# A change to a kernel

A Trainium2 kernel in raw Bass. Each change is traced through the code before it is run; then its result is given, and at the end why.

## The inputs

From the reference program:

~~~python
kernel_name = 'mk_dlrm_tower_d1_rec_r8_9a555a'
~~~

The reference program's inputs, by name, type and shape:

~~~text
r_dense_x: float32 [512, 128]
ids: int32 [512, 26]
tbl_0: float32 [125000, 128]
tbl_1: float32 [1000, 128]
tbl_2: float32 [12500, 128]
tbl_3: float32 [12500, 128]
tbl_4: float32 [1250, 128]
tbl_5: float32 [1000, 128]
tbl_6: float32 [1250, 128]
tbl_7: float32 [12500, 128]
tbl_8: float32 [1000, 128]
tbl_9: float32 [1000, 128]
tbl_10: float32 [1000, 128]
tbl_11: float32 [1250, 128]
tbl_12: float32 [1000, 128]
tbl_13: float32 [1000, 128]
tbl_14: float32 [1000, 128]
tbl_15: float32 [12500, 128]
tbl_16: float32 [1000, 128]
tbl_17: float32 [12500, 128]
tbl_18: float32 [1250, 128]
tbl_19: float32 [1000, 128]
tbl_20: float32 [1250, 128]
tbl_21: float32 [12500, 128]
tbl_22: float32 [12500, 128]
tbl_23: float32 [1250, 128]
tbl_24: float32 [1250, 128]
tbl_25: float32 [1000, 128]
W_top1: float32 [479, 512]
b_top1: float32 [512]
W_top2: float32 [512, 256]
b_top2: float32 [256]
W_top3: float32 [256, 1]
~~~

## The kernel

This version passes the check below.

~~~python
from contextlib import ExitStack
import concourse.bass as bass
from concourse import mybir
P = 128
B = 512
D = 128
NTAB = 26
F = NTAB + 1
DENSE = NTAB
PAIRS = F * (F - 1) // 2
N1, N2 = 512, 256
TILES = B // P
S = 32
SLOTS = P // S
FJ = F - 1
GW = SLOTS * FJ
GM = (SLOTS - 1) * S + FJ
QB = 4
GB = S // QB
BANK = 512
ZC = 3
ZK = PAIRS // ZC
C1, C2 = N1 // P, N2 // P
LOOKUP = [1, 5, 8, 9, 10, 12, 13, 14]
NL = len(LOOKUP)
EARLY = 3
FULL = NL - 1
LATER_T = 2
VOC = 1000
VC = 8
VK = VOC // VC
VM = VK // 16 * 16
ACHUNKS = [2] * (FULL - 1) + [3, 2]
ABEFORE = [sum(ACHUNKS[:_k]) for _k in range(NL + 1)]
VD = 3
RAW = 3
WARM = (4, 15)
ROWB = 3
GATHER = [f for f in range(NTAB) if f not in LOOKUP[:FULL]]
NGA = len(GATHER)
GROUPS = [([DENSE] + GATHER)[_n:min(_n + 4, NGA)] for _n in range(0, NGA, 4)]
GROUPS += [GATHER[-1:]]
NG = len(GROUPS)
def group_of(t, g):
    return [f for f in GROUPS[g] if t < LATER_T or f not in LOOKUP]
def first_tile(k):
    return 0 if k < FULL else LATER_T
AFTER_TABLE = [[] if _k == 0 else [_k - 1] for _k in range(FULL)] + [[]]
BEFORE = sum(AFTER_TABLE, [])[-1] + 1
LATER = list(range(BEFORE, 2 * NG))
LATER_BANKS = [GB * (_k + 1) // (len(LATER) + 1) for _k in range(len(LATER))]
assert NG <= BEFORE
AHEAD = 2
def features_up_to(c):
    return next(n for n in range(F) if n * (2 * F - n - 1) // 2 >= (c + 1) * ZK)
APACK = features_up_to(0)
APACK_MORE = 4
PPACK = 6
DPACK = F - 1 - APACK - APACK_MORE - PPACK
def runs(group):
    out = []
    for k, f in enumerate(group):
        if out and out[-1][1] + out[-1][2] == f:
            out[-1][2] += 1
        else:
            out.append([k, f, 1])
    return out
def build(nc, dense, ids, tables, W1, b1, W2, b2, W3, y):
    fp32 = mybir.dt.float32
    fp32r = mybir.dt.float32r
    u32 = mybir.dt.uint32
    i32 = mybir.dt.int32
    ALU = mybir.AluOpType
    ACT = mybir.ActivationFunctionType
    with ExitStack() as ctx:
        def sb(name, shape, dt=fp32):
            return ctx.enter_context(nc.sbuf_tensor(name, shape, dt))
        def ps(name, shape):
            return ctx.enter_context(nc.psum_tensor(name, shape, fp32))
        def sem(name):
            return ctx.enter_context(nc.semaphore(name))
        ids_sb = sb("ids_sb", [P, TILES, NTAB], i32)
        ids_r = sb("ids_r", [P, TILES, NTAB], fp32r)
        idsT = sb("idsT", [NTAB, B], fp32r)
        rows = sb("rows", [P, ROWB, NGA, D])
        dense_sb = sb("dense_sb", [P, TILES, D])
        ident = sb("ident", [P, P])
        ident_r = sb("ident_r", [P, P], fp32r)
        vnr_i = sb("vnr_i", [P, VC], i32)
        vnr = sb("vnr", [P, VC])
        table_raw = sb("table_raw", [VK, RAW, VC, D])
        table_hi = sb("table_hi", [VK, 2, VC, D], fp32r)
        table_lo = sb("table_lo", [VK, 2, VC, D], fp32r)
        onehot = sb("onehot", [VK, 2, VC, B], fp32r)
        featT = sb("featT", [P, TILES, S, SLOTS, S])
        denseT = sb("denseT", [P, TILES, P])
        gram = sb("gram", [P, 2, FJ, S])
        gramT = sb("gramT", [P, FJ, S])
        away = sb("away", [VK, ACHUNKS[FULL - 1] + ACHUNKS[NL - 1], B])
        z = sb("z", [P, 2, PAIRS])
        zT = sb("zT", [ZK, ZC, 2, P])
        w1z = sb("w1z", [ZK, ZC, N1])
        w1d = sb("w1d", [D, N1])
        w2 = sb("w2", [P, C1, N2])
        w3 = sb("w3", [P, C2])
        b1c = sb("b1c", [P, C1])
        b2c = sb("b2c", [P, C2])
        h1T = sb("h1T", [P, 2, C1, P])
        h2T = sb("h2T", [P, 2, C2, P])
        y_row = sb("y_row", [1, P, TILES])
        ps_tp = [ps(f"ps_tp{i}", [P, 4, P]) for i in range(2)]
        ps_gram = [ps(f"ps_gram{i}", [P, BANK]) for i in range(2)]
        ps_z = ps("ps_z", [P, BANK // P, P])
        ps_h1 = [ps(f"ps_h1{i}", [P, TILES, P]) for i in range(2)]
        last_z = [ps_tp[0][0:ZK, 0, :], ps_z[0:ZK, 1, :], ps_gram[0][0:ZK, 0:P]]
        ps_h2 = [ps("ps_h2", [P, BANK // P, P])] * (TILES - 1) + [ps_tp[1]]
        table_bank = [ps_gram[k % 2] for k in range(FULL)] + [ps_h2[0][:, :, :].rearrange("d t p -> d (t p)")]
        ids_in = sem("ids_in")
        dense_in = sem("dense_in")
        w1_in = sem("w1_in")
        w2_in = sem("w2_in")
        small_in = sem("small_in")
        raw_in = [sem(f"raw_in_{i}") for i in range(RAW)]
        ident_zero = sem("ident_zero")
        ident_ready = sem("ident_ready")
        vnr_ready = sem("vnr_ready")
        rows_in = [[sem(f"rows_in_{t}_{g}") for g in range(NG)] for t in range(TILES)]
        pad_ready = sem("pad_ready")
        rim_ready = sem("rim_ready")
        consts_ready = sem("consts_ready")
        hi_done = sem("hi_done")
        lo_done = sem("lo_done")
        ids_bc = sem("ids_bc")
        idsT_done = sem("idsT_done")
        idsT_ready = sem("idsT_ready")
        onehot_dve = sem("onehot_dve")
        away_done = sem("away_done")
        warm_done = sem("warm_done")
        onehot_act = sem("onehot_act")
        table_done = sem("table_done")
        table_used = sem("table_used")
        group_done = sem("group_done")
        group_used = sem("group_used")
        gram_done = sem("gram_done")
        gram_act = sem("gram_act")
        gram_dve = sem("gram_dve")
        gramT_done = sem("gramT_done")
        z_done = sem("z_done")
        z_pool = sem("z_pool")
        z_act = sem("z_act")
        ztp_done = sem("ztp_done")
        zT_done = sem("zT_done")
        ztp_last = sem("ztp_last")
        zT_first = sem("zT_first")
        h1_done = sem("h1_done")
        h1_relu = sem("h1_relu")
        h2_done = sem("h2_done")
        h2_relu = sem("h2_relu")
        y_done = sem("y_done")
        y_copied = sem("y_copied")
        y_out = sem("y_out")
        block = ctx.enter_context(nc.Block())
        @block.sync
        def _(sp):
            def load_table(k):
                src = tables[LOOKUP[k]].rearrange("(k c) d -> k c d", c=VC)
                if k >= RAW:
                    sp.wait_ge(hi_done, k - RAW + 1)
                    sp.wait_ge(lo_done, k - RAW + 1)
                sp.dma_start(table_raw[0:VM, k % RAW], src[0:VM]).then_inc(raw_in[k % RAW], 16)
                sp.dma_start(table_raw[VM:VK, k % RAW], src[VM:VK]).then_inc(raw_in[k % RAW], 16)
            sp.dma_start(ids_sb[:, :, :], ids.rearrange("(p t) f -> p t f", t=TILES)).then_inc(ids_in, 16)
            for k in range(RAW):
                load_table(k)
            sp.dma_start(dense_sb[:, :, :], dense.rearrange("(p t) d -> p t d", t=TILES)).then_inc(dense_in, 16)
            for k in range(RAW, NL):
                load_table(k)
            sp.dma_start(w1z[:, :, :], W1[0:PAIRS, :].rearrange("(c k) n -> k c n", c=ZC)).then_inc(w1_in, 16)
            sp.dma_start(w1d[:, :], W1[PAIRS:PAIRS + D, :]).then_inc(w1_in, 16)
            sp.dma_start(w2[:, :, :], W2.rearrange("(c p) n -> p c n", p=P)).then_inc(w2_in, 16)
            with nc.allow_non_contiguous_dma(reason="three short vectors laid along the partitions"):
                sp.dma_start(b1c[:, :], b1.rearrange("(c p) -> p c", p=P)).then_inc(small_in, 16)
                sp.dma_start(b2c[:, :], b2.rearrange("(c p) -> p c", p=P)).then_inc(small_in, 16)
                sp.dma_start(w3[:, :], W3.rearrange("(c p) o -> p (c o)", p=P)).then_inc(small_in, 16)
            sp.wait_ge(y_copied, TILES)
            sp.dma_start(y.rearrange("(a b) o -> a (b o)", a=1), y_row[:, :, :].rearrange("a p t -> a (p t)")
                         ).then_inc(y_out, 16)
            sp.wait_ge(y_out, 16)
        @block.gpsimd
        def _(pool):
            nc.gpsimd.memset(ident[:, :], 0.0).then_inc(ident_zero, 1)
            nc.gpsimd.iota(vnr_i[:, :], pattern=[[1, VC]], base=0, channel_multiplier=VC).then_inc(vnr_ready, 1)
            pool.wait_ge(ident_zero, 1)
            nc.gpsimd.affine_select(out=ident[:, :], in_=ident[:, :], compare_op=ALU.not_equal, fill=1.0,
                                    base=0, pattern=[[-1, P]], channel_multiplier=1).then_inc(ident_ready, 1)
            pool.wait_ge(ident_ready, 1)
            nc.gpsimd.memset(gram[P - S:P, :, :, :], 0.0).then_inc(rim_ready, 1)
            pool.wait_ge(ids_in, 16)
            group_nr = {f: g for g, group in enumerate(GROUPS) for f in group}
            for t in range(TILES):
                if t >= ROWB:
                    pool.wait_ge(group_done, NG * (t - ROWB + 1))
                for n, f in enumerate(GATHER):
                    if f not in group_of(t, group_nr[f]):
                        continue
                    pool.indirect_dma_start(
                        out=rows[:, t % ROWB, n, :], out_offset=None, in_=tables[f],
                        in_offset=bass.IndirectOffsetOnAxis(ap=ids_sb[:, t, f:f + 1].bitcast(u32), axis=0),
                    ).then_inc(rows_in[t][group_nr[f]], 16)
            t = TILES - 1
            pool.wait_ge(gramT_done, 2 * (t + 1))
            pool.wait_ge(ztp_done, t - 1)
            for j in range(F - 1 - PPACK, F - 1):
                at = j * (2 * F - j - 1) // 2
                nc.gpsimd.tensor_copy(z[:, t % 2, at:at + F - 1 - j], gramT[:, j, j:FJ]).then_inc(z_pool, 1)
        @block.tensor
        def _(pe):
            def keep_busy(count):
                for _ in range(count):
                    nc.tensor.matmul(ps_z[:, :, :], ident_r[:, :],
                                     ident_r[:, :].rearrange("k (o p) -> k o p", o=1).broadcast_to([P, BANK // P, P]),
                                     start=True, stop=True)
            def broadcast_ids(k):
                f = LOOKUP[k]
                t = first_tile(k)
                if k < EARLY:
                    for t in range(TILES):
                        last = nc.tensor.matmul(ps_h1[k % 2][:, t, :], ids_r[:, t, f:f + 1].broadcast_to([P, P]),
                                                ident_r[:, :], start=True, stop=True)
                else:
                    pe.wait_ge(idsT_ready, 1)
                    last = nc.tensor.matmul(ps_h1[k % 2][0:VK, t:TILES, :].rearrange("k t p -> k (t p)"),
                                            ident_r[0:NTAB, f:f + 1].broadcast_to([NTAB, VK]), idsT[:, t * P:B],
                                            start=True, stop=True)
                last.then_inc(ids_bc, 1)
            def lookup(k):
                if 2 <= k < FULL:
                    pe.wait_ge(table_used, k - 1)
                at = first_tile(k) * P
                pe.wait_ge(hi_done, k + 1)
                pe.wait_ge(lo_done, k + 1)
                for c in range(VC):
                    if c in (0, VD):
                        pe.wait_ge(onehot_dve, 2 * k + c // VD + 1)
                    if c == VD and k + 2 < NL:
                        pe.wait_ge(away_done, ABEFORE[max(k, 1) + 1])
                        broadcast_ids(k + 2)
                    if c >= VC - ACHUNKS[k]:
                        pe.wait_ge(onehot_act, ABEFORE[k + 1] - VC + c + 1)
                    for part in (table_hi, table_lo):
                        last = nc.tensor.matmul(table_bank[k][:, at:B], part[:, k % 2, c, :], onehot[:, k % 2, c, at:B],
                                                start=c == 0 and part is table_hi,
                                                stop=c == VC - 1 and part is table_lo)
                last.then_inc(table_done, 1)
            def transpose_group(n):
                t, g = n // NG, n % NG
                if n >= 2:
                    pe.wait_ge(group_used, n - 1)
                pe.wait_ge(rows_in[t][g], 16 * len([f for f in group_of(t, g) if f != DENSE]))
                for k, f in enumerate(group_of(t, g)):
                    if f == DENSE and t == 0:
                        pe.wait_ge(dense_in, 16)
                    src = dense_sb[:, t, :] if f == DENSE else rows[:, t % ROWB, GATHER.index(f), :]
                    last = nc.tensor.transpose(ps_tp[n % 2][:, k, :], src, ident[:, :])
                last.then_inc(group_done, 1)
            def gram_banks(t, banks):
                if banks[0] == 0:
                    pe.wait_ge(group_used, NG * (t + 1))
                    pe.wait_ge(table_used, FULL if t < LATER_T else NL)
                    if t == 0:
                        pe.wait_ge(pad_ready, 2)
                for g in banks:
                    n = t * GB + g
                    if n >= 2:
                        pe.wait_ge(gram_act, n - 1)
                        pe.wait_ge(gram_dve, n - 1)
                    for k in range(QB):
                        q = g * QB + k
                        last = nc.tensor.matmul(ps_gram[n % 2][0:GM, k * GW:(k + 1) * GW],
                                                featT[:, t, q, :, :].rearrange("d s f -> d (s f)")[:, 1:1 + GM],
                                                featT[:, t, q, :, 0:FJ], start=True, stop=True)
                    last.then_inc(gram_done, 1)
            def transpose_z(t):
                pe.wait_ge(z_done, (F - 1) * (t + 1))
                if t >= 1:
                    pe.wait_ge(zT_done, t)
                for c in range(ZC):
                    last = nc.tensor.transpose(ps_z[0:ZK, c, :], z[:, t % 2, c * ZK:(c + 1) * ZK], ident[:, :])
                last.then_inc(ztp_done, 1)
            def transpose_last_z(c):
                t = TILES - 1
                pe.wait_ge(z_act, APACK if c == 0 else APACK + APACK_MORE)
                if c >= 1:
                    packed = features_up_to(c) - APACK - APACK_MORE
                    pe.wait_ge(z_done, (F - 1) * t + min(packed, DPACK))
                    pe.wait_ge(zT_done, t)
                if c == ZC - 1:
                    pe.wait_ge(z_pool, PPACK)
                nc.tensor.transpose(last_z[c], z[:, t % 2, c * ZK:(c + 1) * ZK], ident[:, :]).then_inc(ztp_last, 1)
            def layer1_last_pairs(c):
                t = TILES - 1
                if c == 0:
                    pe.wait_ge(zT_first, 1)
                else:
                    pe.wait_ge(zT_done, t + c)
                for half in range(2):
                    for n in range(C1 // 2):
                        m = slice((half * C1 // 2 + n) * P, (half * C1 // 2 + n + 1) * P)
                        last = nc.tensor.matmul(ps_h1[half][:, n, :], w1z[:, c, m], zT[:, c, t % 2, :],
                                                start=False, stop=n == C1 // 2 - 1 and c == ZC - 1)
                    if c == ZC - 1:
                        last.then_inc(h1_done, 1)
            def layer1_dense(t, half):
                if t == 0:
                    pe.wait_ge(w1_in, 32)
                else:
                    pe.wait_ge(h1_relu, C1 * (t - 1) + C1 // 2 * (half + 1))
                for n in range(C1 // 2):
                    m = slice((half * C1 // 2 + n) * P, (half * C1 // 2 + n + 1) * P)
                    nc.tensor.matmul(ps_h1[half][:, n, :], w1d[:, m], denseT[:, t, :], start=n == 0, stop=False)
            def layer1(t, half):
                layer1_dense(t, half)
                pe.wait_ge(zT_done, t + 1)
                for n in range(C1 // 2):
                    m = slice((half * C1 // 2 + n) * P, (half * C1 // 2 + n + 1) * P)
                    for c in range(ZC):
                        last = nc.tensor.matmul(ps_h1[half][:, n, :], w1z[:, c, m], zT[:, c, t % 2, :],
                                                start=False, stop=n == C1 // 2 - 1 and c == ZC - 1)
                last.then_inc(h1_done, 1)
            def layer2(t, chunks=range(C1)):
                if t == 0:
                    pe.wait_ge(w2_in, 16)
                elif t < TILES - 1 and chunks[0] == 0:
                    pe.wait_ge(y_copied, t)
                for c in chunks:
                    pe.wait_ge(h1_relu, C1 * t + c + 1)
                    for n in range(C2):
                        last = nc.tensor.matmul(ps_h2[t][:, n, :], w2[:, c, n * P:(n + 1) * P], h1T[:, t % 2, c, :],
                                                start=c == 0 and n == 0, stop=c == C1 - 1 and n == C2 - 1)
                if chunks[-1] == C1 - 1:
                    last.then_inc(h2_done, 1)
            def layer3(t):
                pe.wait_ge(h2_relu, C2 * (t + 1))
                if t == 0:
                    pe.wait_ge(small_in, 48)
                for c in range(C2):
                    last = nc.tensor.matmul(ps_h2[t][0:1, C2, :], w3[:, c:c + 1], h2T[:, t % 2, c, :],
                                            start=c == 0, stop=c == C2 - 1)
                last.then_inc(y_done, 1)
            pe.wait_ge(consts_ready, 2)
            keep_busy(WARM[0])
            pe.wait_ge(consts_ready, 3)
            broadcast_ids(0)
            broadcast_ids(1)
            for t in range(TILES):
                last = nc.tensor.matmul(ps_h2[0][0:NTAB, t, :], ids_r[:, t, :], ident_r[:, :], start=True, stop=True)
            last.then_inc(idsT_done, 1)
            keep_busy(WARM[1])
            pe.wait_ge(ident_ready, 1)
            for k in range(NL):
                lookup(k)
                for n in AFTER_TABLE[k]:
                    transpose_group(n)
            at = 0
            for bank, n in zip(LATER_BANKS, LATER):
                gram_banks(0, range(at, bank))
                transpose_group(n)
                at = bank
            gram_banks(0, range(at, GB))
            gram_banks(1, range(0, 4))
            transpose_group(2 * NG)
            gram_banks(1, range(4, GB))
            transpose_z(0)
            transpose_group(2 * NG + 1)
            for t in range(2, TILES):
                for half in range(2):
                    layer1(t - 2, half)
                transpose_group(NG * t + AHEAD)
                transpose_z(t - 1)
                if t < TILES - 1:
                    transpose_group(NG * t + AHEAD + 1)
                    transpose_group(NG * t + AHEAD + 2)
                    layer2(t - 2, range(0, 2))
                    transpose_group(NG * t + NG - 1)
                    layer2(t - 2, range(2, C1))
                else:
                    layer2(t - 2)
                    layer1(t - 1, 0)
                    transpose_group(NG * t + AHEAD + 1)
                    layer3(t - 2)
                    layer1(t - 1, 1)
                    transpose_group(NG * t + AHEAD + 2)
                    transpose_group(NG * t + NG - 1)
                    layer2(t - 1, range(0, 2))
                gram_banks(t, range(0, 4))
                if t < TILES - 1:
                    layer3(t - 2)
                    transpose_group(NG * (t + 1))
                gram_banks(t, range(4, GB))
                if t < TILES - 1:
                    transpose_group(NG * (t + 1) + 1)
            t = TILES - 1
            for half in range(2):
                layer1_dense(t, half)
            layer2(t - 1, range(2, C1))
            transpose_last_z(0)
            transpose_last_z(1)
            layer1_last_pairs(0)
            transpose_last_z(2)
            layer1_last_pairs(1)
            layer1_last_pairs(2)
            layer2(t)
            layer3(t - 1)
            layer3(t)
        @block.scalar
        def _(act):
            def split_hi(k):
                act.wait_ge(raw_in[k % RAW], 32 * (k // RAW + 1))
                if k >= 2:
                    act.wait_ge(table_done, k - 1)
                nc.scalar.copy(table_hi[:, k % 2], table_raw[:, k % RAW]).then_inc(hi_done, 1)
            def away_at(k):
                return 0 if k % 2 == (FULL - 1) % 2 else ACHUNKS[FULL - 1]
            def write_away(k):
                act.wait_ge(ids_bc, k + 1)
                if k == 0:
                    act.wait_ge(onehot_dve, 2)
                if k >= 2:
                    act.wait_ge(onehot_act, ABEFORE[k - 1])
                t = first_tile(k)
                for a in range(ACHUNKS[k]):
                    c = VC - ACHUNKS[k] + a
                    nc.scalar.activation(away[:, away_at(k) + a, t * P:B],
                                         ps_h1[k % 2][0:VK, t:TILES, :].rearrange("k t p -> k (t p)"),
                                         ACT.Abs, scale=-1.0, bias=vnr[0:VK, c:c + 1]
                                         ).then_inc(away_done, 1)
            def write_onehot(k):
                if k >= 2:
                    act.wait_ge(table_done, k - 1)
                for a in range(ACHUNKS[k]):
                    act.wait_ge(away_done, ABEFORE[2] if k == 0 else ABEFORE[k] + a + 1)
                    at = first_tile(k) * P
                    nc.scalar.activation(onehot[:, k % 2, VC - ACHUNKS[k] + a, at:B], away[:, away_at(k) + a, at:B], ACT.Relu,
                                         scale=-1.0, bias=1.0).then_inc(onehot_act, 1)
            def copy_table(k):
                f = LOOKUP[k]
                act.wait_ge(table_done, k + 1)
                t = first_tile(k)
                nc.scalar.copy(featT[:, t:TILES, :, :, f].rearrange("d t q s -> d t s q"),
                               table_bank[k][:, t * P:B].rearrange("d (t s q) -> d t s q", s=SLOTS, q=S)
                               ).then_inc(table_used, 1)
            def copy_group(n):
                t, g = n // NG, n % NG
                act.wait_ge(group_done, n + 1)
                if DENSE in GROUPS[g]:
                    nc.scalar.copy(denseT[:, t, :], ps_tp[n % 2][:, GROUPS[g].index(DENSE), :])
                for k, f, m in runs(group_of(t, g)):
                    last = nc.scalar.copy(featT[:, t, :, :, f:f + m].rearrange("d q s f -> d f s q"),
                                          ps_tp[n % 2][:, k:k + m, :].rearrange("d f (s q) -> d f s q", q=S))
                last.then_inc(group_used, 1)
            def copy_gram(t, banks):
                if t >= 2:
                    act.wait_ge(gramT_done, 2 * (t - 1))
                for g in banks:
                    n = t * GB + g
                    act.wait_ge(gram_done, n + 1)
                    for s in (0, 1):
                        src = ps_gram[n % 2][s * S:(s + 1) * S, 0:QB * GW].rearrange(
                            "i (q s j) -> i s j q", q=QB, s=SLOTS)[:, s]
                        last = nc.scalar.copy(gram[s * S:(s + 1) * S, t % 2, :, g * QB:(g + 1) * QB], src)
                    last.then_inc(gram_act, 1)
            def pack_pairs(t, features):
                act.wait_ge(gramT_done, 2 * t + (1 if features[0] == 0 else 2))
                act.wait_ge(ztp_done, t - 1)
                for j in features:
                    at = j * (2 * F - j - 1) // 2
                    nc.scalar.copy(z[:, t % 2, at:at + F - 1 - j], gramT[:, j, j:FJ]).then_inc(z_act, 1)
            def relu1(t, half):
                if t == 0:
                    act.wait_ge(small_in, 48)
                act.wait_ge(h1_done, 2 * t + half + 1)
                for n in range(half * C1 // 2, (half + 1) * C1 // 2):
                    nc.scalar.activation(h1T[:, t % 2, n, :], ps_h1[n // 2][:, n % 2, :], ACT.Relu,
                                         bias=b1c[:, n:n + 1]).then_inc(h1_relu, 1)
            def relu2(t):
                act.wait_ge(h2_done, t + 1)
                for n in range(C2):
                    nc.scalar.activation(h2T[:, t % 2, n, :], ps_h2[t][:, n, :], ACT.Relu,
                                         bias=b2c[:, n:n + 1]).then_inc(h2_relu, 1)
            act.wait_ge(consts_ready, 1)
            nc.scalar.activation(away[:, 0, 0:VC], vnr[0:VK, :], ACT.Abs).then_inc(warm_done, 1)
            act.wait_ge(warm_done, 1)
            act.wait_ge(pad_ready, 1)
            nc.scalar.copy(featT[:, TILES // 2:TILES, :, 0:SLOTS - 1, F:S],
                           featT[:, 0:TILES // 2, :, 0:SLOTS - 1, F:S]).then_inc(pad_ready, 1)
            act.wait_ge(consts_ready, 3)
            split_hi(0)
            write_away(1)
            split_hi(1)
            write_away(0)
            write_onehot(0)
            for k in range(1, NL):
                write_onehot(k)
                if k == 1:
                    act.wait_ge(idsT_done, 1)
                    nc.scalar.copy(idsT[:, :], ps_h2[0][0:NTAB, :, :].rearrange("f t p -> f (t p)")
                                   ).then_inc(idsT_ready, 1)
                if k + 1 < NL:
                    write_away(k + 1)
                    split_hi(k + 1)
                copy_table(k - 1)
                for n in AFTER_TABLE[k - 1]:
                    copy_group(n)
            copy_table(NL - 1)
            for n in AFTER_TABLE[NL - 1]:
                copy_group(n)
            at = 0
            for bank, n in zip(LATER_BANKS, LATER):
                copy_gram(0, range(at, bank))
                copy_group(n)
                at = bank
            copy_gram(0, range(at, GB))
            copy_gram(1, range(0, 4))
            copy_group(2 * NG)
            copy_gram(1, range(4, GB))
            copy_group(2 * NG + 1)
            for t in range(2, TILES):
                for half in range(2):
                    relu1(t - 2, half)
                copy_group(NG * t + AHEAD)
                if t == TILES - 1:
                    relu2(t - 2)
                    relu1(t - 1, 0)
                copy_group(NG * t + AHEAD + 1)
                if t == TILES - 1:
                    relu1(t - 1, 1)
                for g in range(AHEAD + 2, NG):
                    copy_group(NG * t + g)
                if t < TILES - 1:
                    relu2(t - 2)
                copy_gram(t, range(0, 4))
                if t < TILES - 1:
                    copy_group(NG * (t + 1))
                copy_gram(t, range(4, GB))
                if t < TILES - 1:
                    copy_group(NG * (t + 1) + 1)
            t = TILES - 1
            pack_pairs(t, range(APACK))
            pack_pairs(t, range(APACK, APACK + APACK_MORE))
            act.wait_ge(ztp_last, 1)
            act.wait_ge(h1_done, 2 * (t - 1))
            nc.scalar.copy(zT[:, 0, t % 2, :], last_z[0]).then_inc(zT_first, 1)
            relu2(t - 1)
            relu1(t, 0)
            relu1(t, 1)
            relu2(t)
        @block.vector
        def _(dve):
            def split_lo(k):
                dve.wait_ge(hi_done, k + 1)
                if k >= 2:
                    dve.wait_ge(table_done, k - 1)
                nc.vector.tensor_tensor(table_lo[:, k % 2], table_raw[:, k % RAW], table_hi[:, k % 2].bitcast(fp32),
                                        ALU.subtract).then_inc(lo_done, 1)
            def write_onehot(k, starts):
                if k == 0:
                    dve.wait_ge(ids_bc, 1)
                else:
                    dve.wait_ge(away_done, ABEFORE[k + 1] if k >= 2 else ACHUNKS[1])
                if k >= 2:
                    dve.wait_ge(table_done, k - 1)
                t = first_tile(k)
                for c in starts:
                    end = VD if c == 0 else VC - ACHUNKS[k]
                    part = [VK, end - c, B - t * P]
                    nc.vector.tensor_tensor(
                        onehot[:, k % 2, c:end, t * P:B],
                        ps_h1[k % 2][0:VK, t:TILES, :].rearrange("k t (o p) -> k o (t p)", o=1).broadcast_to(part),
                        vnr[0:VK, c:end].rearrange("k (c o) -> k c o", o=1).broadcast_to(part),
                        ALU.is_equal).then_inc(onehot_dve, 1)
            def copy_gram(t, banks):
                for g in banks:
                    n = t * GB + g
                    dve.wait_ge(gram_done, n + 1)
                    if g == 0 and t >= 2:
                        dve.wait_ge(gramT_done, 2 * (t - 1))
                    if n == 0:
                        dve.wait_ge(rim_ready, 1)
                    for s in (2, 3):
                        rows_of = slice(s * S, min((s + 1) * S, GM))
                        src = ps_gram[n % 2][rows_of, 0:QB * GW].rearrange(
                            "i (q s j) -> i s j q", q=QB, s=SLOTS)[:, s]
                        last = nc.vector.tensor_copy(gram[rows_of, t % 2, :, g * QB:(g + 1) * QB], src)
                    last.then_inc(gram_dve, 1)
            def transpose_gram(t, part):
                low, high = (0, APACK) if part == 0 else (APACK, FJ)
                dve.wait_ge(gram_act, (t + 1) * GB)
                dve.wait_ge(gram_dve, (t + 1) * GB)
                if t >= 1:
                    dve.wait_ge(z_done, (F - 1) * t)
                nc.vector.transpose(gramT[:, low:high, :].rearrange("b j i -> b (j i)"),
                                    gram[:, t % 2, low:high, :].rearrange("p j q -> p (j q)")).then_inc(gramT_done, 1)
            def pack_pairs(t, features):
                dve.wait_ge(gramT_done, 2 * (t + 1))
                if t >= 2:
                    dve.wait_ge(ztp_done, t - 1)
                for j in features:
                    at = j * (2 * F - j - 1) // 2
                    nc.vector.tensor_copy(z[:, t % 2, at:at + F - 1 - j], gramT[:, j, j:FJ]).then_inc(z_done, 1)
            def copy_zT(t):
                dve.wait_ge(ztp_done, t + 1)
                if t >= 2:
                    dve.wait_ge(h1_done, 2 * (t - 1))
                nc.vector.tensor_copy(zT[:, :, t % 2, :], ps_z[0:ZK, 0:ZC, :]).then_inc(zT_done, 1)
            def copy_last_zT(c):
                t = TILES - 1
                dve.wait_ge(ztp_last, c + 1)
                dve.wait_ge(h1_done, 2 * (t - 1))
                nc.vector.tensor_copy(zT[:, c, t % 2, :], last_z[c]).then_inc(zT_done, 1)
            def copy_y(t):
                dve.wait_ge(y_done, t + 1)
                nc.vector.tensor_copy(y_row[:, :, t], ps_h2[t][0:1, C2, :]).then_inc(y_copied, 1)
            dve.wait_ge(vnr_ready, 1)
            nc.vector.tensor_copy(vnr[:, :], vnr_i[:, :]).then_inc(consts_ready, 1)
            dve.wait_ge(ident_ready, 1)
            nc.vector.tensor_copy(ident_r[:, :], ident[:, :]).then_inc(consts_ready, 1)
            nc.vector.memset(featT[:, 0:TILES // 2, :, 0:SLOTS - 1, F:S], 0.0).then_inc(pad_ready, 1)
            dve.wait_ge(ids_in, 16)
            nc.vector.tensor_copy(ids_r[:, :, :], ids_sb[:, :, :]).then_inc(consts_ready, 1)
            dve.wait_ge(consts_ready, 3)
            write_onehot(0, [0, VD])
            split_lo(0)
            for k in range(1, NL):
                write_onehot(k, [0])
                split_lo(k)
                write_onehot(k, [VD])
            copy_gram(0, range(GB))
            transpose_gram(0, 0)
            copy_gram(1, range(0, 1))
            transpose_gram(0, 1)
            copy_gram(1, range(1, 2))
            pack_pairs(0, range(0, 8))
            copy_gram(1, range(2, 3))
            pack_pairs(0, range(8, 17))
            copy_gram(1, range(3, 4))
            pack_pairs(0, range(17, F - 1))
            copy_gram(1, range(4, GB))
            copy_zT(0)
            for part in range(2):
                transpose_gram(1, part)
            pack_pairs(1, range(F - 1))
            for t in range(2, TILES):
                copy_zT(t - 1)
                if t == TILES - 1:
                    copy_y(t - 2)
                copy_gram(t, range(0, 5))
                if t < TILES - 1:
                    copy_y(t - 2)
                copy_gram(t, range(5, GB))
                for part in range(2):
                    transpose_gram(t, part)
                pack_pairs(t, range(F - 1) if t < TILES - 1 else range(APACK + APACK_MORE, F - 1 - PPACK))
            copy_last_zT(1)
            copy_last_zT(2)
            copy_y(TILES - 2)
            copy_y(TILES - 1)
_INS = ["r_dense_x", "ids"] + [f"tbl_{i}" for i in range(NTAB)] + ["W_top1", "b_top1", "W_top2", "b_top2", "W_top3"]
def kernel(**inputs):
    import numpy as _np
    import concourse.bacc as _bacc
    from concourse import mybir as _mybir
    from concourse.bass_utils import run_bass_kernel_spmd as _run
    nc = _bacc.Bacc("TRN2", target_bir_lowering=False, num_devices=1)
    arrays, aps = {}, []
    for name in _INS:
        a = _np.ascontiguousarray(inputs[name])
        arrays[f"in_{name}"] = a
        aps.append(nc.dram_tensor(f"in_{name}", a.shape, _mybir.dt.from_np(a.dtype), kind="ExternalInput").ap())
    y = nc.dram_tensor("out_y", (B, 1), _mybir.dt.float32, kind="ExternalOutput").ap()
    dense, ids = aps[0:2]
    W1, b1, W2, b2, W3 = aps[2 + NTAB:]
    build(nc, dense, ids, aps[2:2 + NTAB], W1, b1, W2, b2, W3, y)
    r = _run(nc, [arrays], core_ids=[0])
    return r.results[0]["out_y"]
~~~

## The check

Each version is built for the chip and then run in the instruction-level simulator with its race detector on. The run must end, and the outputs must be finite and agree with the reference within bounds. A version can fail by a data race, a semaphore race, a deadlock, NaN or inf, wrong values, a read of memory that it has not written, or a refusal by the build. The simulator fills memory that was never written with NaN and refuses most reads of bytes that still belong to an earlier tile. The race detector takes semaphore waits and drains, with what follows from them, as order. Queue order serves between TensorE's matmuls and transposes, except in the row-tile case below; on another engine it does not order a compute instruction's write after an earlier compute instruction's read, whatever the distance. It also counts as data races, when nothing orders them, two engines on one PSUM bank and 32-partition quadrant, reads included; two matmuls from different row tiles of one tiling mode into one bank and quadrant; and two Pool instructions in which different Q7 cores both read or both write the same 16 partitions, the cores being counted from each operand's start partition. A wait on an engine's compute instruction covers its earlier compute instructions. Most reads of SBUF or PSUM bytes last written under another tensor's name are refused, padding included.

## Change 1, to the kernel above

~~~diff
--- before.py
+++ after.py
@@ -54,9 +54,9 @@
 def features_up_to(c):
     return next(n for n in range(F) if n * (2 * F - n - 1) // 2 >= (c + 1) * ZK)
 APACK = features_up_to(0)
-APACK_MORE = 4
-PPACK = 6
-DPACK = F - 1 - APACK - APACK_MORE - PPACK
+PACK_ACT = [range(0, 3), range(APACK, APACK + 4)]
+PACK_POOL = [range(3, APACK), range(F - 7, F - 1)]
+PACK_DVE = range(APACK + 4, F - 7)
 def runs(group):
     out = []
     for k, f in enumerate(group):
@@ -113,6 +113,7 @@
         ps_z = ps("ps_z", [P, BANK // P, P])
         ps_h1 = [ps(f"ps_h1{i}", [P, TILES, P]) for i in range(2)]
         last_z = [ps_tp[0][0:ZK, 0, :], ps_z[0:ZK, 1, :], ps_gram[0][0:ZK, 0:P]]
+        last_h2 = [ps_tp[1][:, 0, :], ps_gram[1][:, 0:P]]
         ps_h2 = [ps("ps_h2", [P, BANK // P, P])] * (TILES - 1) + [ps_tp[1]]
         table_bank = [ps_gram[k % 2] for k in range(FULL)] + [ps_h2[0][:, :, :].rearrange("d t p -> d (t p)")]
         ids_in = sem("ids_in")
@@ -208,11 +209,12 @@
                         in_offset=bass.IndirectOffsetOnAxis(ap=ids_sb[:, t, f:f + 1].bitcast(u32), axis=0),
                     ).then_inc(rows_in[t][group_nr[f]], 16)
             t = TILES - 1
-            pool.wait_ge(gramT_done, 2 * (t + 1))
             pool.wait_ge(ztp_done, t - 1)
-            for j in range(F - 1 - PPACK, F - 1):
-                at = j * (2 * F - j - 1) // 2
-                nc.gpsimd.tensor_copy(z[:, t % 2, at:at + F - 1 - j], gramT[:, j, j:FJ]).then_inc(z_pool, 1)
+            for part in range(2):
+                pool.wait_ge(gramT_done, 2 * t + part + 1)
+                for j in PACK_POOL[part]:
+                    at = j * (2 * F - j - 1) // 2
+                    nc.gpsimd.tensor_copy(z[:, t % 2, at:at + F - 1 - j], gramT[:, j, j:FJ]).then_inc(z_pool, 1)
         @block.tensor
         def _(pe):
             def keep_busy(count):
@@ -289,13 +291,11 @@
                 last.then_inc(ztp_done, 1)
             def transpose_last_z(c):
                 t = TILES - 1
-                pe.wait_ge(z_act, APACK if c == 0 else APACK + APACK_MORE)
+                pe.wait_ge(z_act, sum(len(js) for js in PACK_ACT[0:min(c, 1) + 1]))
+                pe.wait_ge(z_pool, sum(len(js) for js in PACK_POOL[0:c // 2 + 1]))
                 if c >= 1:
-                    packed = features_up_to(c) - APACK - APACK_MORE
-                    pe.wait_ge(z_done, (F - 1) * t + min(packed, DPACK))
+                    pe.wait_ge(z_done, (F - 1) * t + min(features_up_to(c) - PACK_DVE[0], len(PACK_DVE)))
                     pe.wait_ge(zT_done, t)
-                if c == ZC - 1:
-                    pe.wait_ge(z_pool, PPACK)
                 nc.tensor.transpose(last_z[c], z[:, t % 2, c * ZK:(c + 1) * ZK], ident[:, :]).then_inc(ztp_last, 1)
             def layer1_last_pairs(c):
                 t = TILES - 1
@@ -330,7 +330,7 @@
             def layer2(t, chunks=range(C1)):
                 if t == 0:
                     pe.wait_ge(w2_in, 16)
-                elif t < TILES - 1 and chunks[0] == 0:
+                elif chunks[0] == 0:
                     pe.wait_ge(y_copied, t)
                 for c in chunks:
                     pe.wait_ge(h1_relu, C1 * t + c + 1)
@@ -339,11 +339,19 @@
                                                 start=c == 0 and n == 0, stop=c == C1 - 1 and n == C2 - 1)
                 if chunks[-1] == C1 - 1:
                     last.then_inc(h2_done, 1)
+            def layer2_last():
+                t = TILES - 1
+                for n in range(C2):
+                    for c in range(C1):
+                        pe.wait_ge(h1_relu, C1 * t + c + 1)
+                        last = nc.tensor.matmul(last_h2[n], w2[:, c, n * P:(n + 1) * P], h1T[:, t % 2, c, :],
+                                                start=c == 0, stop=c == C1 - 1)
+                    last.then_inc(h2_done, 1)
             def layer3(t):
-                pe.wait_ge(h2_relu, C2 * (t + 1))
                 if t == 0:
                     pe.wait_ge(small_in, 48)
                 for c in range(C2):
+                    pe.wait_ge(h2_relu, C2 * t + c + 1)
                     last = nc.tensor.matmul(ps_h2[t][0:1, C2, :], w3[:, c:c + 1], h2T[:, t % 2, c, :],
                                             start=c == 0, stop=c == C2 - 1)
                 last.then_inc(y_done, 1)
@@ -404,12 +412,12 @@
                 layer1_dense(t, half)
             layer2(t - 1, range(2, C1))
             transpose_last_z(0)
+            layer1_last_pairs(0)
             transpose_last_z(1)
-            layer1_last_pairs(0)
             transpose_last_z(2)
             layer1_last_pairs(1)
             layer1_last_pairs(2)
-            layer2(t)
+            layer2_last()
             layer3(t - 1)
             layer3(t)
         @block.scalar
@@ -469,10 +477,10 @@
                             "i (q s j) -> i s j q", q=QB, s=SLOTS)[:, s]
                         last = nc.scalar.copy(gram[s * S:(s + 1) * S, t % 2, :, g * QB:(g + 1) * QB], src)
                     last.then_inc(gram_act, 1)
-            def pack_pairs(t, features):
-                act.wait_ge(gramT_done, 2 * t + (1 if features[0] == 0 else 2))
+            def pack_pairs(t, part):
+                act.wait_ge(gramT_done, 2 * t + part + 1)
                 act.wait_ge(ztp_done, t - 1)
-                for j in features:
+                for j in PACK_ACT[part]:
                     at = j * (2 * F - j - 1) // 2
                     nc.scalar.copy(z[:, t % 2, at:at + F - 1 - j], gramT[:, j, j:FJ]).then_inc(z_act, 1)
             def relu1(t, half):
@@ -485,8 +493,11 @@
             def relu2(t):
                 act.wait_ge(h2_done, t + 1)
                 for n in range(C2):
-                    nc.scalar.activation(h2T[:, t % 2, n, :], ps_h2[t][:, n, :], ACT.Relu,
-                                         bias=b2c[:, n:n + 1]).then_inc(h2_relu, 1)
+                    src = last_h2[n] if t == TILES - 1 else ps_h2[t][:, n, :]
+                    if t == TILES - 1:
+                        act.wait_ge(h2_done, t + n + 1)
+                    nc.scalar.activation(h2T[:, t % 2, n, :], src, ACT.Relu, bias=b2c[:, n:n + 1]
+                                         ).then_inc(h2_relu, 1)
             act.wait_ge(consts_ready, 1)
             nc.scalar.activation(away[:, 0, 0:VC], vnr[0:VK, :], ACT.Abs).then_inc(warm_done, 1)
             act.wait_ge(warm_done, 1)
@@ -545,11 +556,11 @@
                 if t < TILES - 1:
                     copy_group(NG * (t + 1) + 1)
             t = TILES - 1
-            pack_pairs(t, range(APACK))
-            pack_pairs(t, range(APACK, APACK + APACK_MORE))
+            pack_pairs(t, 0)
             act.wait_ge(ztp_last, 1)
             act.wait_ge(h1_done, 2 * (t - 1))
             nc.scalar.copy(zT[:, 0, t % 2, :], last_z[0]).then_inc(zT_first, 1)
+            pack_pairs(t, 1)
             relu2(t - 1)
             relu1(t, 0)
             relu1(t, 1)
@@ -659,7 +670,7 @@
                 copy_gram(t, range(5, GB))
                 for part in range(2):
                     transpose_gram(t, part)
-                pack_pairs(t, range(F - 1) if t < TILES - 1 else range(APACK + APACK_MORE, F - 1 - PPACK))
+                pack_pairs(t, range(F - 1) if t < TILES - 1 else PACK_DVE)
             copy_last_zT(1)
             copy_last_zT(2)
             copy_y(TILES - 2)
~~~

### Trace

**1. Hunks in diff order.**
- Constants: `PACK_ACT`, `PACK_POOL`, `PACK_DVE` replace three counts and split the last tile's 26 features.
- `last_h2`: aliases `ps_tp[1][:, 0, :]` and `ps_gram[1][:, 0:P]`.
- Pool tail: two parts, waits on `gramT_done`, increments `z_pool`; touches `gramT` and `z`.
- `transpose_last_z`: new thresholds on `z_act` and `z_pool`; the `z_done` wait is rewritten with `PACK_DVE`, its values unchanged.
- `layer2`: drops `t < TILES - 1` from the `y_copied` wait. New `layer2_last` increments `h2_done` twice.
- `layer3`: the `h2_relu` wait moves inside the `c` loop, for every tile.
- PE tail: `layer1_last_pairs(0)` moves before `transpose_last_z(1)`, and `layer2_last()` replaces `layer2(t)`.
- ScalarE: `pack_pairs` by part, `relu2` with the last tile's sources, part 1 packed after the `zT` copy.
- VectorE: packs `PACK_DVE`.

**2. Feature split.** `ZK` = 351/3 = 117. `features_up_to(0)`: n=4 gives 98 and n=5 gives 120, so 5. `features_up_to(1)`: n=11 gives 231 and n=12 gives 246, so 12. `features_up_to(2)`: n=25 gives 350 and n=26 gives 351, so 26. `APACK` = 5. ScalarE has 0–2 and 5–8, Pool has 3–4 and 20–25, VectorE has 9–19. That is 7+8+11 = 26, each feature once.

**3. Thresholds of `transpose_last_z`.**
- c=0 waits for `z_act` 3 and `z_pool` 2, covering features 0–4 (columns up to 120, of which 117 are needed).
- c=1 waits for `z_act` 7, `z_pool` 2 and `z_done` 78 + min(12−9, 11) = 81. That covers features 0–11, up to column 246, and 234 are needed.
- c=2 waits for `z_pool` 8 and `z_done` 78 + 11 = 89, so all features.

Every column read is written.

**4. Pool tail.** Does Pool read `gramT` too early or overwrite a live `z`? Part 0 waits for `gramT_done` 7, which is the t=3 transpose of rows 0–4, and reads rows 3 and 4. Part 1 waits for 8 and reads rows 20–25. The t=3 part 1 transpose writes rows 5–25, disjoint from rows 3 and 4. `z[:, 1]` was last read by `transpose_z(1)`, and `pool.wait_ge(ztp_done, t - 1)` is 2, which covers it. All operands are SBUF with start partition 0, so each core stays on its own partitions. This closes.

**5. Tail cycle.** ScalarE packs 0–2, then `act.wait_ge(ztp_last, 1)`. PE's transpose 0 needs only `z_act` 3 and Pool's first two copies. ScalarE copies `zT` and signals `zT_first`; PE runs `layer1_last_pairs(0)`. ScalarE then packs 5–8 to reach `z_act` 7, PE transposes 1 and 2, VectorE raises `zT_done` to 4 and 5, and PE's `pe.wait_ge(zT_done, t + c)` values 4 and 5 are met. No cycle.

**6. `last_h2` banks.** `NGA` = 19 and `NG` = 6, so the last group is 23, in `ps_tp[1]`, read by ScalarE's `copy_group(23)`. `layer2_last` waits for `h1_relu` 13 first, a later ScalarE instruction. `ps_gram[1]` was last read for n=31 by ScalarE (before `relu1(3)`) and by VectorE (before its z packing, which PE waited for). Each group sits alone in its bank, so `start=c == 0` clears nothing that is still accumulating. `h2_done` goes 3, 4, 5, and `relu2(3)` waits for 4, then 5. While n=1 is being accumulated in `ps_gram[1]`, ScalarE reads `ps_tp[1]`: separate banks.

**7. `layer3(3)`.** With c=0 it waits for `h2_relu` 7 and writes `ps_tp[1][0:1, 2, :]`. The remaining `relu2(3)` read is `ps_gram[1]`, another bank. The early start is sound here.

**8. `layer3` on the earlier tiles.** There `relu2(t)` reads `ps_h2[t][:, 0, :]` and then `ps_h2[t][:, 1, :]`, and `layer3` writes `ps_h2[t][0:1, C2, :]`, all in the one bank `ps_h2`. The old wait, `C2 * (t + 1)`, came after both reads. The new wait for c=0 is `C2 * t + 1`, which comes after the first read only. Does another wait order the second read before the write?
- t=2: `layer3(2)` follows `layer2_last()`, whose `h1_relu` 13 comes from `relu1(3, 0)`, issued after `relu2(2)`. Covered.
- t=0: `layer3(0)` follows `gram_banks(2, range(0, 4))`. Its n=19 waits for `gram_act` 18, a copy for n=17, issued by ScalarE after `relu2(0)`. Covered.
- t=1: this runs inside the t=3 trip, in the `else` branch, and needs its own trace.

**9. `layer3(1)`.** PE order in the t=3 trip is `layer1(1, ·)`, `transpose_group(20)`, `transpose_z(2)`, `layer2(1)`, `layer1(2, 0)`, `transpose_group(21)`, `layer3(1)`. ScalarE order is `relu1(1, ·)`, `copy_group(20)`, `relu2(1)`, `relu1(2, 0)`, `copy_group(21)`.

PE's waits from `layer2(1)` on, besides `y_copied` 1 (`copy_y(0)`, in VectorE's t=2 trip):
- `h1_relu` up to 8, which is `relu1(1)`, before `relu2(1)`.
- In `layer1(2, 0)`: `h1_relu` 4·1 + 2 = 6, and `zT_done` 3 from VectorE's `copy_zT(2)`.
- In `transpose_group(21)`: `group_used` 20, meaning groups 0–19, before `relu2(1)`, plus `rows_in`.
- In `layer3(1)`, c=0: `h2_relu` 2·1 + 0 + 1 = 3, the first `relu2(1)` activation.

`zT_done` 3 does not help: `copy_zT(2)` waits for `ztp_done` 3 and `h1_done` 2, and its earlier VectorE work concerns the gram and packing of tile 2. None of it waits for the second activation of `relu2(1)`, which itself waits for PE's `layer2(1)`, issued after `transpose_z(2)`.

Thus, once `h2_relu` is 3, PE may write `ps_h2` partition 0 while ScalarE reads `ps_h2[:, 1, :]` over all 128 partitions. The columns are disjoint, but the bank and quadrant 0 are shared. The Trainium skill's PSUM page says a TensorE write beside a ScalarE read there collides even at disjoint columns and must be guarded by bank × quadrant. The `h2_relu` 4 wait comes only before the second matmul, after the first was issued.

**10. Remaining places.** The `y_copied` change leaves `layer2(0)`, `(1)` and `(2)` with the same waits, as `layer2(3)` is no longer called. `last_z[0]` in `ps_tp[0]` follows `copy_group(22)` through the `z_act` wait. `last_z[2]` in `ps_gram[0]` follows both engines' gram copies. `zT[:, 0, 1]` is written after `h1_done` 4, so tile 1's layer 1 has finished reading it. These close.

**11. Weighing.** The only fault found is step 9: tile 1's first `layer3` matmul is not ordered against the second `relu2(1)` read of the same bank. The early wait suits tile 3, whose halves have two banks, and is masked on tiles 0 and 2. For tile 1 the two accesses are unordered by any semaphore, so the race detector is expected to report a PSUM bank conflict. No deadlock or earlier failure was found.

Verdict before the run: it fails with a data race (chance of passing: 4 in 100).

### Result

The version failed with a data race.

~~~text
PsumBankConflict: PSUM bank conflict (core 0): PE WRITE(ps_h2) and the earlier Activation READ(ps_h2) both use PSUM bank 7, partitions 0-31, and nothing orders them: the earlier instruction is Activation instruction #154 and engine PE is only synchronized with Activation instructions through #153.
Prior Instruction I-1350 : ACT Activation out=[dt.float32@h2T_set+384:[[512, 128], [1, 128]]] in=[dt.float32@ps_h2_set+128:[[512, 128], [1, 128]], dt.float32@b2c_set+1:[[2, 128], [1, 1]], 1, 0] func=ActivationFunctionType.Relu  update:S[h2_relu]++1
Current Instruction I-933 :  PE Matmult wait:S[h2_relu]>=3 out=[dt.float32@ps_h2_set+256:[[512, 1], [1, 128]]] in=[dt.float32@h2T_set+256:[[512, 128], [1, 128]], dt.float32@w3_set:[[2, 128], [1, 1]]] start_tensor_calc=True stop_tensor_calc=False tile_size=(128, 32) tile_position=(0, 0) 
~~~

## Trying a fix

Step 9 of the trace found this fault. The message's PE Matmult waiting for h2_relu>=3 is layer3(1) with c=0, and Activation instruction #154, reading ps_h2_set+128, is the second read of relu2(1), in PSUM bank 7, partitions 0-31. A repair can order that read first.

~~~diff
--- before.py
+++ after.py
@@ -352,5 +352,5 @@
                     pe.wait_ge(small_in, 48)
                 for c in range(C2):
-                    pe.wait_ge(h2_relu, C2 * t + c + 1)
+                    pe.wait_ge(h2_relu, C2 * t + (c + 1 if t == TILES - 1 else C2))
                     last = nc.tensor.matmul(ps_h2[t][0:1, C2, :], w3[:, c:c + 1], h2T[:, t % 2, c, :],
                                             start=c == 0, stop=c == C2 - 1)
~~~

For tiles 0 to 2 the first matmul of layer3 now waits for h2_relu 2, 4 and 6, so both reads of relu2 come before the write, as in the kernel before the change. Tile 3 keeps 7 and then 8, with its halves in two banks. The waited activations depend only on layer2, issued earlier by PE, so no cycle arises. The remaining risk is a second fault in the reordered tail that the first one hid. Chance of passing: 88 in 100.

The patched version passed the check.

The run confirms that the patched version passes; it was not run on a chip. The patch cures the fault, giving up the early first `layer3` matmul on tile 1; on tiles 0 and 2 other waits already covered both reads. In the forecast, "depend only on layer2" is false: ScalarE runs `relu2(2)` after `pack_pairs(t, 1)`, which waits for `gramT_done` 8. That work needs nothing from `layer3(2)`, so no cycle follows.

## Why change 1 failed

The rule that decides the case is in the message and in the Trainium skill's PSUM page: a TensorE write beside a ScalarE read in one bank and quadrant raises an error, disjoint columns included. Before the change, `pe.wait_ge(h2_relu, C2 * (t + 1))` stood ahead of the first `layer3` matmul and put both `relu2(t)` reads before the write, on every tile. A chip run in which the two overlap would be harmed (not run).

The trace in hindsight. Step 9 decided it, naming the exact pair and the threshold. Step 8 rightly separated tiles 0 and 2, which other waits cover: `gram_act` 18 for t=0, `h1_relu` 13 for t=2. The recount agrees: features 7+8+11 = 26, `z_done` 81 and 89, `h2_done` 4 and 5 for tile 3.

The pass of the patched version bears out, for the simulator, steps 4 to 7 and 10: it leaves the Pool packing, the tail order and the `last_h2` banks as the change wrote them. The trace named no second fault, and none showed.

To carry over. When a wait is split per chunk inside a helper that every tile calls, check for each tile whether a chunk that may still be read shares a PSUM bank and quadrant with the write, and, where it does, whether another wait orders the two. Banks separated for the last tile do not protect the others.
